# A change to a kernel

A Trainium2 kernel in raw Bass. Each change is traced through the code before it is run; then its result is given, and at the end why.

## The inputs

From the reference program:

~~~python
kernel_name = 'mk_gnn_ffn_d2_gnn_r8_1fa3ff'
~~~

The reference program's inputs, by name, type and shape:

~~~text
x: float32 [3750, 512]
src: int32 [60000]
dst: int32 [60000]
edge_type_8: int32 [60000]
edge_weight: float32 [60000]
L0_gnn_Wfc: float32 [8, 64, 512]
L0_gnn_Wa: float32 [8, 128]
L0_gnn_w1: float32 [256, 512]
L0_gnn_b1: float32 [256]
L0_gnn_w2: float32 [512, 256]
L0_gnn_b2: float32 [512]
L0_gnn_ln_g: float32 [512]
L0_gnn_ln_b: float32 [512]
L0_ffn_gate_weight: float32 [512, 16]
L0_ffn_w1: float32 [16, 512, 512]
L0_ffn_b1: float32 [16, 512]
L0_ffn_w2: float32 [16, 512, 512]
L0_ffn_b2: float32 [16, 512]
L1_gnn_W: float32 [512, 512]
L1_gnn_a_src: float32 [8, 64]
L1_gnn_a_dst: float32 [8, 64]
L1_gnn_et_emb: float32 [8, 8]
L1_gnn_ln_gamma: float32 [512]
L1_gnn_ln_beta: float32 [512]
L1_ffn_Wr: float32 [8, 512]
L1_ffn_br: float32 [8]
L1_ffn_W1: float32 [8, 512, 256]
L1_ffn_b1: float32 [8, 256]
L1_ffn_W2: float32 [8, 256, 512]
L1_ffn_b2: float32 [8, 512]
~~~

## The kernel

This version passes the check below. Parts that the changes do not touch are left out, as marked.

~~~python
from contextlib import ExitStack
import concourse.bass as bass
from concourse import mybir
F32 = mybir.dt.float32
BF16 = mybir.dt.bfloat16
I32 = mybir.dt.int32
ALU = mybir.AluOpType
ACT = mybir.ActivationFunctionType
AX = mybir.AxisListType.X
P = 128
N = 3750
D = 512
# ... lines 13 to 19 left out
J = GE // P
# ... lines 21 to 28 left out
GS = GC - 2 * TBLK
# ... lines 30 to 43 left out
SLOTS = 8
# ... lines 45 to 62 left out
CB = 6
# ... lines 64 to 88 left out
def setup(k):
    nc = k.nc
    with ExitStack() as ctx:
        sem = lambda n: nc.alloc_semaphore(name="setup_" + n)
# ... lines 93 to 147 left out
def front(k, name, layer, I, w_dram, a_src_dram, a_dst_dram):
    nc = k.nc
    slope = 0.01 if layer == 0 else 0.2
    with ExitStack() as ctx:
        sem = lambda n: nc.alloc_semaphore(name=name + n)
# ... lines 153 to 208 left out
        wa_ready, scored, s_copied, s_stored, scattered, table_ready = (
            sem("wa_ready"), sem("scored"), sem("s_copied"), sem("s_stored"), sem("scattered"), sem("table_ready"))
        z_ready, z_copied, z_stored = sem("z_ready"), sem("z_copied"), [sem(f"z_stored{u}") for u in range(2)]
        gathered = [sem(f"gathered{n}") for n in range(GS * J)]
# ... lines 213 to 227 left out
        block_cols = lambda g: slice(g * GE, (g + 1) * GE)
        picked_at = lambda i, j: slice((i * J + j) * P, (i * J + j + 1) * P)
        sums = [k.ps[n] for n in (7, 2, 3, 4, 1)]
        MP = -(-CL // 512)
        piece = lambda m: slice(m * 512, min(CL, (m + 1) * 512))
        turns_at = TURNS_AT[layer]
        turn_order = [turns_at[m] for m in sorted(turns_at)]
        with nc.Block() as block:
            @block.sync
            def _(sp):
                def load_x(b):
                    rows = I["x"] if layer == 0 else k.x_rows
                    last = NT // SBT - 1
                    full = SBT - 1 if layer == 0 and b == last else SBT
                    sp.dma_start(k.x[:, b * SBT:b * SBT + full, :],
                                 rows[b * SBT * P:(b * SBT + full) * P, :].rearrange("(t p) d -> p t d", p=P)).then_inc(x_loaded[b], 16)
                    if layer == 0 and b == last:
                        sp.wait_ge(x_padded, 1)
                        sp.dma_start(k.x[0:N - (NT - 1) * P, NT - 1, :], rows[(NT - 1) * P:N, :]).then_inc(x_loaded[b], 16)
                load_x(0)
                sp.dma_start(w[:, :, :], w_dram.rearrange("(c p) n -> p c n", p=P)).then_inc(loaded, 16)
                sp.dma_start(a_b[:, 0, :], a_src_dram.partition_broadcast(P)).then_inc(loaded, 16)
                sp.dma_start(a_b[:, 1, :], a_dst_dram.partition_broadcast(P)).then_inc(loaded, 16)
                for b in range(1, NT // SBT):
                    load_x(b)
                if layer == 0:
                    sp.dma_start(dst_i, I["dst_groups"]).then_inc(dst_loaded, 16)
                    sp.dma_start(src_i, I["src_list"].rearrange("(p n) -> p n", p=P)).then_inc(dst_loaded, 16)
                    sp.dma_start(k.src_groups[:, :], I["src_groups"]).then_inc(lists_loaded, 16)
                    sp.dma_start(k.src_chunks[:, :], I["src_chunks"]).then_inc(lists_loaded, 16)
                    sp.wait_ge(filled, 1)
                    fill = z[:, :, :].rearrange("p a d -> p (a d)")[:, 0:(EPAD + NPAD) * H // P // 5]
                    sp.dma_start(k.first_scores.rearrange("(p a r) h -> p a (r h)", p=P, a=5),
                                 fill.unsqueeze(1).to_broadcast([P, 5, (EPAD + NPAD) * H // P // 5])).then_inc(table_filled, 16)
                for c in range(CH):
                    rows = slice(c * H, (c + 1) * H)
                    if layer == 0:
                        sp.dma_start(wide[rows, :].bitcast(I32), I["dst_list"][c * CL:(c + 1) * CL + 2].partition_broadcast(H)).then_inc(wide_loaded, 16)
                    else:
                        sp.dma_start(wide[rows, 0:CL], I["weight_list"][c * CL:(c + 1) * CL].partition_broadcast(H)).then_inc(wide_loaded, 16)
                        sp.dma_start(e[rows, :].bitcast(I32), I["type_list"][c * CL:(c + 1) * CL].partition_broadcast(H)).then_inc(kinds_loaded, 16)
                if layer == 1:
                    sp.dma_start(et[:, :], I["et_by_kind"]).then_inc(kinds_loaded, 16)
                sp.wait_ge(s_copied, 2)
                sp.dma_start(k.src_scores.rearrange("(t p) h -> p t h", p=P), k.s_src[:, :, :]).then_inc(s_stored, 16)
                keys, tiles = (a.rearrange("(c f) -> c f", c=CH)[:, 0:S] for a in (k.src_key, k.src_tile))
                def load_rows(c):
                    if c >= 2:
                        sp.wait_ge(onehot_ready, (c - 1) * TBLK)
                    sp.dma_start(row_slots[c % 2][:, 0, :], keys[c].partition_broadcast(P)).then_inc(keys_loaded[c % 2], 16)
                    if c >= 2:
                        sp.wait_ge(mask_done, (c - 1) * TBLK)
                    sp.dma_start(row_slots[c % 2][:, 1, :], tiles[c].partition_broadcast(P)).then_inc(tiles_loaded[c % 2], 16)
                if layer == 1:
                    load_rows(0)
                for n in range(NT):
                    if layer == 0 and n == 4:
                        sp.wait_ge(parts_ready, 1)
                        sp.dma_start(k.src_key.rearrange("(p n) -> p n", p=P), split[:, 0, :]).then_inc(parts_stored, 16)
                        sp.dma_start(k.src_tile.rearrange("(p n) -> p n", p=P), split[:, 1, :]).then_inc(parts_stored, 16)
                    if layer == 0 and n == 10:
                        sp.wait_ge(parts_stored, 32)
                        load_rows(0)
                    sp.wait_ge(z_copied, n + 1)
                    sp.dma_start(k.z_rows.rearrange("(t p) d -> t p d", p=P)[n], z[:, n % 2, :]).then_inc(z_stored[n % 2], 16)
                sp.wait_ge(z_ready, NT)
                load_rows(1)
                load_rows(2)
                load_rows(3)
                if layer == 1:
                    sp.dma_start(bounds, k.run_bounds.rearrange("a p n -> p a n")).then_inc(bounds_loaded, 16)
                for c in range(4, CH):
                    load_rows(c)
                if layer == 0:
                    sp.wait_ge(bounds_ready, 4)
                    sp.dma_start(k.run_bounds.rearrange("a p n -> p a n"), bounds).then_inc(bounds_stored, 16)
            @block.gpsimd
            def _(pool):
                def pick(i):
                    for j in range(J):
# ... lines 308 to 313 stand in the diff
                    nc.gpsimd.memset(k.x[:, NT - 1, :], 0.0).then_inc(x_padded, 1)
                    nc.gpsimd.memset(z[:, :, :], -BIG).then_inc(filled, 1)
                    pool.wait_ge(lists_loaded, 32)
                if layer == 0:
                    pool.wait_ge(s_stored, 16)
                else:
                    pool.wait_ge(s_copied, 2)
                for i in range(PICKS_BEFORE[layer]):
                    pick(i)
                if layer == 0:
# ... lines 324 to 329 stand in the diff
                    pool.wait_ge(s_stored, 16)
                for i in range(PICKS_BEFORE[layer], GS):
                    pick(i)
            @block.vector
            def _(dve):
                v = nc.vector
                chain = Chain(dve, chain_sem)
                def stats(b):
                    dve.wait_ge(x_loaded[b], 32 if layer == 0 and b == NT // SBT - 1 else 16)
                    for j in range(SBT):
                        ins = v.bn_stats(bn[:, b % 2, j, :], k.x[:, b * SBT + j, :])
                    chain(ins)
                    for j in range(SBT):
                        ins = v.bn_aggr(k.mv[:, b * SBT + j, :], bn[:, b % 2, j, :])
                    ins.then_inc(var_ready, 1)
                def norm(b):
                    dve.wait_ge(std_ready, b + 1)
                    chain(v.reciprocal(k.rstd[:, b * SBT:(b + 1) * SBT], std[:, b * SBT:(b + 1) * SBT]))
                    for j in range(SBT):
                        n = b * SBT + j
                        if n >= 2:
                            dve.wait_ge(hn_turned, n - 1)
                        normalise(k, hn[:, n % 2, :], n).then_inc(hn_ready, 1)
                stats(0)
                stats(1)
                norm(0)
                dve.wait_ge(loaded, 48)
                prod = d[:, 0:KC * D].rearrange("p (c n) -> p c n", c=KC)
                for s in range(2):
                    chain(v.tensor_tensor(prod, w[:, :, :], a_b[:, s, :].unsqueeze(1).to_broadcast([P, KC, D]), ALU.mult))
                    ins = v.tensor_reduce(wa[:, :, s * H:(s + 1) * H], prod.rearrange("p c (h d) -> p c h d", h=H), AX, ALU.add)
                    if s == 0:
                        chain(ins)
                ins.then_inc(wa_ready, 1)
                for b in range(1, NT // SBT):
                    if b + 1 < NT // SBT:
                        stats(b + 1)
                    norm(b)
                dve.wait_ge(s_turned, NSG)
                scores = k.ps[5][:, 0:NT * 2 * H].rearrange("p (t s h) -> p t s h", t=NT, s=2)
                v.tensor_copy(k.s_src[:, :, :], scores[:, :, 0, :]).then_inc(s_copied, 1)
                v.tensor_copy(k.s_dst[:, :, :], scores[:, :, 1, :]).then_inc(s_copied, 1)
                dve.wait_ge(s_copied, 2)
                left = k.s_src[:, :, :]
                for part in range(3):
                    ins = v.tensor_copy(table[:, part], left)
                    if part < 2:
                        chain(ins)
                        chain(v.tensor_tensor(rest[:, :, :], left, table[:, part], ALU.subtract))
                        left = rest[:, :, :]
                ins.then_inc(table_ready, 1)
                dst = wide[:, :].bitcast(I32)
                def make_bounds(step):
                    if step == 0:
                        dve.wait_ge(wide_loaded, 16 * CH)
                        chain(v.tensor_tensor(bounds[:, PREV, :], dst[:, 0:CL], dst[:, 1:CL + 1], ALU.is_equal))
                    elif step == 1:
                        chain(v.tensor_tensor(bounds[:, NEXT, :], dst[:, 2:CL + 2], dst[:, 1:CL + 1], ALU.is_equal))
                    elif step == 2:
                        chain(v.tensor_tensor_scan(bounds[:, TO_FIRST, :], bounds[:, PREV, :], bounds[:, PREV, :], 1.0, ALU.min, ALU.min))
                    elif step == 3:
                        chain(v.tensor_tensor_scan(bounds[:, TO_LAST, ::-1], bounds[:, NEXT, ::-1], bounds[:, NEXT, ::-1], 1.0, ALU.min, ALU.min))
                    else:
                        v.tensor_scalar(bounds[:, step - 4, :], bounds[:, step - 4, :], 1.0, BIG, ALU.subtract, ALU.mult).then_inc(bounds_ready, 1)
                def count_ends(t):
                    chain(v.tensor_scalar(cmp[:, 0:NGR - 1], g256[:, 0:NGR - 1], incl[:, t:t + 1], 0.0, ALU.is_lt, ALU.add, accum_out=kt[:, t:t + 1]))
                def count_steps(t):
                    v.scalar_tensor_tensor(freed[0:1, 0:NGR], k.steps[0:1, 0:NGR], kg[0:1, t:t + 1], freed[0:1, 0:NGR], ALU.is_ge, ALU.add)
                    chain(v.scalar_tensor_tensor(ck, k.steps[:, :], kt[:, t:t + 1], ck, ALU.is_gt, ALU.add))
                if layer == 0:
                    dve.wait_ge(dst_loaded, 32)
                    v.tensor_copy(k.dst_groups[:, :], dst_i)
                    v.tensor_single_scalar(part_i[:, 0, :], src_i, P - 1, ALU.bitwise_and)
                    v.tensor_scalar(upper, src_i, float(HT * P), None, ALU.is_ge)
                    chain(v.tensor_single_scalar(part_i[:, 1, :], src_i, 7, ALU.logical_shift_right))
                    v.scalar_tensor_tensor(split[:, 0, :], upper, float(P), part_i[:, 0, :], ALU.mult, ALU.add)
                    chain(v.scalar_tensor_tensor(split[:, 1, :], upper, -float(HT), part_i[:, 1, :], ALU.mult, ALU.add))
                    dve.sem_inc(parts_ready, 1)
                    v.tensor_single_scalar(part_i[:, 0, :], dst_i, P - 1, ALU.bitwise_and)
                    chain(v.tensor_single_scalar(part_i[:, 1, :], dst_i, 7, ALU.logical_shift_right))
# ... lines 410 to 490 left out
            def _(pe):
# ... lines 492 to 559 left out
                def turn_block(m):
                    kind, n = turn_order[m]
                    if kind == "g":
                        for j in range(J):
                            pe.wait_ge(gathered[n * J + j], 16 * CH)
# ... lines 565 to 591 left out
            def _(act):
# ... lines 593 to 633 left out
                for m, (kind, n) in enumerate(turn_order):
                    if (kind, n) == ("d", 0):
                        act.wait_ge(scattered, 16 * NT)
# ... lines 637 to 696 left out
                far = scan(d, upto, True)
                chain(v.scalar_tensor_tensor(d[:, :], far, init[:, 0:1], d[:, :], ALU.add, ALU.max))
                if layer == 1:
                    chain(v.tensor_scalar(d[:, :], d[:, :], 0.0, None, ALU.max))
                for n in range(PIECES):
                    at = slice(n * PW, (n + 1) * PW)
                    v.tensor_tensor(e[:, at], e[:, at], d[:, at], ALU.subtract).then_inc(to_act, 1)
                ag = av.rearrange("p c g j h -> p (g j) c h")
                for n in range(TURNS):
                    dve.wait_ge(back_pe, n + 1)
                    v.tensor_copy(ag[:, n, :, :], k.ps[2 + n % TR][:, 0:P].rearrange("p (c h) -> p c h", c=CH)).then_inc(back_out, 1)
            @block.scalar
            def _(act):
                for n in range(PIECES):
                    at = slice(n * PW, (n + 1) * PW)
                    act.wait_ge(to_act, n + 1)
                    nc.scalar.activation(e[:, at], e[:, at], ACT.Exp).then_inc(from_act, 1)
            @block.tensor
            def _(pe):
                for n in range(3):
                    pe.wait_ge(to_pe, 2 * n + 1)
                    nc.tensor.matmul(k.ps[0][0:H, 0:2 * CH], k.head_sel[:, :], cc[:, n // 2, :, :].rearrange("p a c -> p (a c)"),
                                     start=True, stop=True).then_inc(from_pe, 1)
                    pe.wait_ge(to_pe, 2 * n + 2)
                    shifted = carry[:, 2:CH + 2] if n == 2 else carry[:, 0:CH]
                    nc.tensor.matmul(k.ps[1][:, 0:CH], k.head_sel_t[:, :], shifted, start=True, stop=True).then_inc(from_pe, 1)
                for n in range(TURNS):
                    if n % PT == 0:
                        pe.wait_ge(from_act, n // PT + 1)
                    if n >= TR:
                        pe.wait_ge(back_out, n - TR + 1)
                    nc.tensor.transpose(k.ps[2 + n % TR][:, 0:P], e[:, n * P:(n + 1) * P], k.ident[:, :]).then_inc(back_pe, 1)
def aggregate(k, name, layer):
    nc = k.nc
    with ExitStack() as ctx:
        sem = lambda n: nc.alloc_semaphore(name=name + n)
        sb = lambda n, s, d: ctx.enter_context(nc.sbuf_tensor(name + n, s, d))
        zg = sb("zg", [P, SLOTS, J, D], F32)
        msg = sb("msg", [P, MS, J * 2, HW], F32)
        onehot = sb("onehot", [P, OS - 1, J, P], F32)
        spare = [a[:, :, :].rearrange("p t h -> p (t h)")[:, 0:P] for a in (k.s_src, k.s_dst)]
        lanes_of = lambda m, j: onehot[:, m, j, :] if m < OS - 1 else spare[j]
        prepared, msg_ready, summed, evicted, cleared, chain_sem = (
            sem("prepared"), sem("msg_ready"), sem("summed"), sem("evicted"), sem("cleared"), sem("chain"))
        group_ready, slot_free = sem("group_ready"), sem("slot_free")
        gathered = [sem(f"gathered{r}") for r in range(SLOTS)]
        lanes = k.ps[4][:, 0:P]
        scale = [k.ps[5 + u][:, 0:J * H] for u in range(COEF)]
        zslots = zg[:, :, :, :].rearrange("p r j d -> p r (j d)")
        with nc.Block() as block:
            @block.scalar
            def _(act):
                def evict(n):
                    act.wait_ge(evicted, n + 1)
                    t = act.value_load(k.step_tile[0:1, bass.ds(n, 1)], min_val=0, max_val=NT - 1)
                    act.wait_ge(summed, n + (HEAD - 1))
                    nc.scalar.copy(k.acc_all[:, bass.ds(t * 2, 2), :], k.banks[:, bass.ds(((t + 1) & 1) * 2, 2), 0:HW]).then_inc(evicted, 1)
                def prepare(n):
                    if n >= COEF:
                        act.wait_ge(msg_ready, n)
                    g = act.value_load(k.step_group[0:1, bass.ds(n, 1)], min_val=0, max_val=NGR - 1)
                    act.wait_ge(summed, n + (HEAD - MS + 1))
                    coef = k.alpha[:, bass.ds(g * (J * H), J * H)]
                    nc.scalar.copy(msg[:, n % MS, :, HD:HW], coef.rearrange("p (u h) -> p u h", u=J * 2))
                    nc.scalar.copy(scale[n % COEF], coef).then_inc(prepared, 1)
                act.sem_inc(evicted, 1)
                act.sem_inc(msg_ready, 2)
                act.wait_ge(cleared, 1)
                prepare(0)
                prepare(1)
                for n in range(STEPS):
                    evict(n)
                    prepare(n + 2)
                evict(STEPS)
                act.wait_ge(summed, STEPS + HEAD)
                nc.scalar.copy(k.acc_all[:, NT * 2:, :], k.banks[:, (NT - 1) % 2 * 2:(NT - 1) % 2 * 2 + 2, 0:HW]).then_inc(evicted, 1)
                act.wait_ge(evicted, STEPS + 3)
            @block.gpsimd
            def _(pool):
                for g in range(NGR):
# ... lines 777 to 782 stand in the diff
                                                bass.IndirectOffsetOnAxis(k.src_groups[:, n:n + 1], 0)).then_inc(gathered[r], 16)
            @block.sync
            def _(sp):
                def free(n):
                    steps = sp.value_load(k.group_freed[0:1, n:n + 1], min_val=3, max_val=STEPS + 2)
                    sp.wait_ge(msg_ready, steps)
                    sp.sem_inc(slot_free, 1)
                for g in range(NGR):
                    sp.wait_ge(gathered[g % SLOTS], (g // SLOTS + 1) * (16 * J))
                    sp.sem_inc(group_ready, 1)
                    if AHEAD <= g < AHEAD + NGR - SLOTS:
                        free(g - AHEAD)
            @block.vector
            def _(dve):
                v = nc.vector
                v.memset(k.banks[:, 0:4, :], 0.0)
                v.tensor_copy(lanes, k.iota[:, :]).then_inc(cleared, 1)
                dve.wait_ge(cleared, 1)
                for n in range(STEPS):
                    m = n % MS
                    g = dve.value_load(k.step_group[0:1, n:n + 1], min_val=0, max_val=NGR - 1)
                    dve.wait_ge(summed, n + 1 + HEAD - OS)
                    for j in range(J):
                        v.tensor_scalar(lanes_of(n % OS, j), lanes, k.step_base[:, n:n + 1],
                                        k.dst_groups[:, bass.ds(g * J + j, 1)], ALU.add, ALU.is_equal)
                    dve.wait_ge(prepared, n + 1)
                    dve.wait_ge(group_ready, g + 1)
                    z = zslots[:, bass.ds(g & (SLOTS - 1), 1), :].rearrange("p a (u h d) -> p (a u) h d", h=H // 2, d=DH)
                    v.tensor_tensor(msg[:, m, :, 0:HD].rearrange("p u (h d) -> p u h d", d=DH), z,
                                    bcast_last(scale[n % COEF].rearrange("p (u h) -> p u h", u=J * 2), DH), ALU.mult).then_inc(msg_ready, 1)
                chain = Chain(dve, chain_sem)
                dve.wait_ge(evicted, STEPS + 3)
                den = k.acc_all[:, 2:, HD:HW]
                inv = k.den_inv[:, :].rearrange("p (u h) -> p u h", h=H // 2)
                if layer == 0:
                    chain(v.tensor_scalar(inv, den, 1e-30, None, ALU.max))
                else:
                    chain(v.tensor_scalar(inv, den, 1e-10, None, ALU.add))
                chain(v.reciprocal(k.den_inv[:, :], k.den_inv[:, :]))
            @block.tensor
            def _(pe):
                bank = lambda t, half: bass.ds((t & 1) * 2 + half, 1)
                def open_tile(t):
                    for half in range(2):
                        mm = nc.tensor.matmul(k.banks[:, bank(t, half), 510:512].rearrange("p a n -> p (a n)"), k.zero_bf[:, :], k.zero_bf[:, 0:2],
                                              start=True, stop=True, skip_group_check=True)
                    return mm
                pe.wait_ge(cleared, 1)
                pe.sem_inc(summed, HEAD)
                open_tile(0)
                for n in range(STEPS):
                    m = n % MS
                    t = pe.value_load(k.step_tile[0:1, n + LATE:n + LATE + 1], min_val=0, max_val=NT - 1)
                    pe.wait_ge(msg_ready, n + 3)
                    for j in range(J):
                        for half in range(2):
                            nc.tensor.matmul(k.banks[:, bank(t, half), 0:HW].rearrange("p a n -> p (a n)"), lanes_of(n % OS, j), msg[:, m, j * 2 + half, :],
                                             start=False, stop=True, skip_group_check=True)
                    pe.wait_ge(evicted, n + 3)
                    open_tile(t + 1).then_inc(summed, 1)
def node_sums(k, t, n):
    return k.acc_all[:, t * 2 + 2:(t + n) * 2 + 2, 0:HD]
def halves(a):
    return a.rearrange("p t (a n) -> p (t a) n", a=2)
def tile_moments(k, chain, mv, stat, src):
    v = k.nc.vector
    for j in range(TB):
        ins = v.bn_stats(stat[:, j, :], src[:, j, :])
    chain(ins)
    for j in range(TB):
        ins = v.bn_aggr(mv[:, j, :], stat[:, j, :])
    return ins
def add_branch(k, dve, chain, n, res, mv, std, std_ready, gain, offset):
    v = k.nc.vector
    for j in range(TB):
        ins = v.scalar_tensor_tensor(res[:, j, :], res[:, j, :], mv[:, j, 0:1], gain, ALU.subtract, ALU.mult)
    chain(ins)
    dve.wait_ge(std_ready, n + 1)
    chain(v.reciprocal(std, std))
    for j in range(TB):
# ... lines 863 to 882 left out
def finish_layer0(k, I):
    nc = k.nc
    name = "fin0_"
    with ExitStack() as ctx:
        sem = lambda n: nc.alloc_semaphore(name=name + n)
# ... lines 888 to 1091 left out
def finish_layer1(k, I):
    nc = k.nc
    name = "fin1_"
    with ExitStack() as ctx:
        sem = lambda n: nc.alloc_semaphore(name=name + n)
# ... lines 1097 to 1201 left out
def choose_tokens(k, I):
    nc = k.nc
    name = "choose_"
    with ExitStack() as ctx:
        sem = lambda n: nc.alloc_semaphore(name=name + n)
# ... lines 1207 to 1355 left out
def experts0(k, I):
# ... lines 1357 to 1359 left out
    U = 2
    with ExitStack() as ctx:
        sem = lambda n: nc.alloc_semaphore(name=name + n)
# ... lines 1363 to 1376 left out
        gathered = [sem(f"gathered{u}") for u in range(U)]
# ... lines 1378 to 1388 left out
        with nc.Block() as block:
# ... lines 1390 to 1401 left out
            def _(pool):
                def gather(n, u):
                    wait_here(pool, gather_tok_ready, n + 1, passed)
                    for q in range(Q0):
                        pool.indirect_dma_start(xg[:, u, q, :], None, k.hn_rows[:, :],
                                                bass.IndirectOffsetOnAxis(gather_tok[:, u, q:q + 1], 0)).then_inc(gathered[u], 16)
# ... lines 1408 to 1464 left out
            def _(pe):
                def turn(n, u, i, h_count):
                    pe.wait_ge(gathered[u], i * (16 * Q0) + 16 * Q0)
# ... lines 1468 to 1492 left out
def route1(k, I):
    nc = k.nc
    name = "route1_"
    with ExitStack() as ctx:
        sem = lambda n: nc.alloc_semaphore(name=name + n)
# ... lines 1498 to 1644 left out
def experts1(k, I):
    nc = k.nc
    name = "exp1_"
    with ExitStack() as ctx:
        sem = lambda n: nc.alloc_semaphore(name=name + n)
# ... lines 1650 to 1762 left out
def combine1(k, out):
    nc = k.nc
    name = "combine_"
    with ExitStack() as ctx:
        sem = lambda n: nc.alloc_semaphore(name=name + n)
# ... lines 1768 to 1772 left out
        gathered = [sem(f"gathered{j}") for j in range(CB)]
        R = NT // CB
        with nc.Block() as block:
            @block.vector
            def _(dve):
# ... lines 1778 to 1781 left out
                with dve.Fori(0, R) as i:
                    chain.enter(i, CB)
                    for j in range(CB):
                        xt = k.x[:, i * CB + j, :]
                        dve.wait_ge(gathered[j], i * 32 + 32)
# ... lines 1787 to 1791 left out
            def _(pool):
                with pool.Fori(0, R) as i:
                    for j in range(CB):
                        wait_here(pool, idx_ready, i * CB + (j + 1), passed)
                        for s in range(2):
                            pool.indirect_dma_start(yg[:, j, s, :], None, k.slot_out[:, :],
                                                    bass.IndirectOffsetOnAxis(idx[:, j, s:s + 1], 0)).then_inc(gathered[j], 16)
# ... lines 1799 to 1829 left out
        k.before = sb("before", [P, P], F32)
# ... lines 1831 to 1915 left out
    I = {n: nc.dram_tensor("in_" + n, v.shape, mb.dt.from_np(v.dtype), kind="ExternalInput").ap() for n, v in arrays.items()}
# ... lines 1917 to 1920 left out
~~~

## The check

Each version is built for the chip and then run in the instruction-level simulator with its race detector on. The run must end, and the outputs must be finite and agree with the reference within bounds. A version can fail by a data race, a semaphore race, a deadlock, NaN or inf, wrong values, a read of memory that it has not written, or a refusal by the build. The simulator fills memory that was never written with NaN and refuses most reads of bytes that still belong to an earlier tile. The race detector takes semaphore waits and drains, with what follows from them, as order. Queue order serves between TensorE's matmuls and transposes, except in the row-tile case below; on another engine it does not order a compute instruction's write after an earlier compute instruction's read, whatever the distance. It also counts as data races, when nothing orders them, two engines on one PSUM bank and 32-partition quadrant, reads included; two matmuls from different row tiles of one tiling mode into one bank and quadrant; and two Pool instructions in which different Q7 cores both read or both write the same 16 partitions, the cores being counted from each operand's start partition. A wait on an engine's compute instruction covers its earlier compute instructions. Most reads of SBUF or PSUM bytes last written under another tensor's name are refused, padding included.

## Change 1, to the kernel above

~~~diff
--- before.py
+++ after.py
@@ -308,6 +308,8 @@
                         for c in range(CH):
                             n = ((G0 + i) * J + j) * CH + c
                             at = (i * J + j) * P + c * H
+                            if c % 8 == 4:
+                                pool.wait_ge(gathered[i * J + j], 16 * c)
                             pool.indirect_dma_start(picked[:, at:at + H], None, k.src_scores[:, :],
                                                     bass.IndirectOffsetOnAxis(k.src_chunks[:, n:n + 1], 0)).then_inc(gathered[i * J + j], 16)
                 if layer == 0:
@@ -324,6 +326,8 @@
                     pool.wait_ge(first_ready, 1)
                     pool.wait_ge(table_filled, 16)
                 for n in range(NT):
+                    if n % 8 == 4:
+                        pool.wait_ge(scattered, 16 * n)
                     pool.indirect_dma_start(k.first_scores[:, :], bass.IndirectOffsetOnAxis(k.first_edge[:, n:n + 1], 0),
                                             k.s_dst[:, n, :], None).then_inc(scattered, 16)
                 if layer == 1:
@@ -777,6 +781,8 @@
                     r = g % SLOTS
                     if g >= SLOTS:
                         pool.wait_ge(slot_free, g - SLOTS + 1)
+                    if g % 4 == 3:
+                        pool.wait_ge(gathered[(g - 1) % SLOTS], (g - 1) // SLOTS * (16 * J) + 16 * J)
                     for j in range(J):
                         n = g * J + j
                         pool.indirect_dma_start(zg[:, r, j, :], None, k.z_rows[:, :],
~~~

### Trace

1. The hunks in order.
- Hunk 1, `front`, Pool `pick(i)`: before the gather of chunk `c` with `c % 8 == 4`, a wait `gathered[i * J + j] >= 16 * c`. Buffers near it: `picked`, `k.src_scores`, `k.src_chunks`.
- Hunk 2, `front`, Pool scatter loop: before scatter `n` with `n % 8 == 4`, a wait `scattered >= 16 * n`. Buffers near it: `k.first_scores`, `k.first_edge`, `k.s_dst`.
- Hunk 3, `aggregate`, Pool group loop: for `g % 4 == 3`, after the `slot_free` wait, a wait on `gathered[(g - 1) % SLOTS]`. No operand, shape, bank or address changes, and no wait is removed.

2. Sizes. `rows = slice(c * H, (c + 1) * H)` fills 128 partitions over CH chunks, and `at:at + H` fills P columns of `picked`. So CH * H = 128, and `H // 2` heads per half with `u=J * 2` halves fits H = 8, CH = 16. N = 3750 over P = 128 gives NT = 30. `spare` has two entries indexed by `j`, so J = 2. The constants themselves are left out, but the wait values below are formulas in them.

3. Hunk 1 by hand, i = 0, j = 0. c = 0..3 issue four gathers, each `.then_inc(gathered[0], 16)`. At c = 4 the wait is 64, exactly four full increments. c = 4..11 bring the issued total to 192, and at c = 12 the wait is 192. c = 12..15 end at 256, which PE's `pe.wait_ge(gathered[n * J + j], 16 * CH)` uses. For j = 1 the semaphore is `gathered[1]` and starts from zero.

4. Could increments from a later gather meet the wait at 64? The Trainium skill's DMA page warns that a count shared by DMAs in flight can be reached by pieces of a later one, and that only the full increment means landed. At the wait, only four gathers on that semaphore have been issued, and the fifth stands behind the wait in Pool's program. Their sum is 64, so every one must have landed. There is one semaphore per (i, j) in `range(GS * J)`, so another pick adds nothing.

5. Could hunk 1 hang Pool? The awaited increments come from DMAs already issued, with their source waits (`s_stored`, `lists_loaded`) passed earlier. They need no later Pool instruction and no action from PE. The wait finishes by itself.

6. Hunk 2: n = 4 waits for 64 after scatters 0..3; n = 12 for 192; n = 20 for 320; last n = 28 for 448 after 28 scatters. Scatters 28 and 29 bring the total to 480 = `16 * NT`, ACT's value. Printed increments of `scattered` are only this one. In flight at each wait are only scatters before n, so the threshold equals the total issued. The completion needs no engine; `first_ready` and `table_filled` were waited for before the loop. For layer 1 the front is entered with its own name for `sem`, and the same counts hold.

7. Hunk 3: g = 3 waits `gathered[2] >= 0 + 32`; group 2 has issued two gathers of 16. g = 7 waits `gathered[6] >= 32`. g = 11 has g - 1 = 10, slot 2, value 1 * 32 + 32 = 64; groups 2 and 10 issued 64 in all. Middle trip g = 19: group 18, slot 2, 2 * 32 + 32 = 96, groups 2, 10, 18. The index g - 1 never wraps below zero, since g is at least 3. The next issuer on that slot is group g + 7, behind this wait in Pool. The value is again the whole issued sum.

8. Does hunk 3 close a cycle with `slot_free`? SP waits for `gathered[g % SLOTS]` at `(g // SLOTS + 1) * (16 * J)`, then `free(g - AHEAD)` waits for `msg_ready`. Pool's new wait stands after its `slot_free` wait and needs only group g - 1, already issued. It delays group g until g - 1 has landed, without needing SP, DVE or ACT. No edge leads from that landing back to group g's issue, so no cycle forms.

9. Do SP's waits on the same semaphores turn loose? They are unchanged, and waiting does not alter the value. Delay of Pool's issue adds order only. Lines left out around `turn_block` and ACT cannot be read, yet added Pool order removes none of theirs.

10. Weighing: three sets of waits, each at the exact sum of issued increments, none dependent on later work. The riskiest is the slot-shared `gathered[(g - 1) % SLOTS]`, closed by `(g - 1) // SLOTS * (16 * J) + 16 * J` matching the issues so far. The forecast is a pass.

Verdict before the run: it passes the check (chance of passing: 96 in 100).

### Result

The version passed the check. It also gave the right result on a Trainium2 chip.

## Why change 1 passed

A near version failed with a semaphore race:

~~~text
SemaphoreRace: Pool (I-312) waits for semaphore $135 front0_gathered0 >= 96, which can be met by Pool (I-291) (incremented it to 16), Pool (I-294) (incremented it to 32), Pool (I-297) (incremented it to 48), Pool (I-300) (incremented it to 64), Pool (I-303) (incremented it to 80), Pool (I-306) (incremented it to 96) and also by Pool (I-294) (incremented it to 32), Pool (I-297) (incremented it to 48), Pool (I-300) (incremented it to 64), Pool (I-303) (incremented it to 80), Pool (I-306) (incremented it to 96), Pool (I-309) (incremented it to 112): on hardware the wait may pass after either.
~~~

From that version to this one:

~~~diff
--- before.py
+++ after.py
@@ -309,6 +309,6 @@
                             n = ((G0 + i) * J + j) * CH + c
                             at = (i * J + j) * P + c * H
-                            if c % 8 == 7:
-                                pool.wait_ge(gathered[i * J + j], 16 * (c - 1))
+                            if c % 8 == 4:
+                                pool.wait_ge(gathered[i * J + j], 16 * c)
                             pool.indirect_dma_start(picked[:, at:at + H], None, k.src_scores[:, :],
                                                     bass.IndirectOffsetOnAxis(k.src_chunks[:, n:n + 1], 0)).then_inc(gathered[i * J + j], 16)
@@ -327,6 +327,6 @@
                     pool.wait_ge(table_filled, 16)
                 for n in range(NT):
-                    if n % 8 == 7:
-                        pool.wait_ge(scattered, 16 * (n - 1))
+                    if n % 8 == 4:
+                        pool.wait_ge(scattered, 16 * n)
                     pool.indirect_dma_start(k.first_scores[:, :], bass.IndirectOffsetOnAxis(k.first_edge[:, n:n + 1], 0),
                                             k.s_dst[:, n, :], None).then_inc(scattered, 16)
@@ -782,6 +782,6 @@
                     if g >= SLOTS:
                         pool.wait_ge(slot_free, g - SLOTS + 1)
-                    if g % 2 == 1:
-                        pool.wait_ge(gathered[(g - 1) % SLOTS], (g - 1) // SLOTS * (16 * J) + 16)
+                    if g % 4 == 3:
+                        pool.wait_ge(gathered[(g - 1) % SLOTS], (g - 1) // SLOTS * (16 * J) + 16 * J)
                     for j in range(J):
                         n = g * J + j
~~~

The change could most easily have broken at a wait on a semaphore that several gathers in flight share. `if c % 8 == 4` with `pool.wait_ge(gathered[i * J + j], 16 * c)` keeps it right. At c = 4 exactly four gathers are issued, 4 * 16 = 64, so only all of them can meet the wait.

The near version waited at c = 7 for 16 * 6 = 96 with seven gathers issued, 112 in all. The message shows this: 96 can be met by I-291 to I-306, or by I-294 to I-309 without I-291.

The same difference stands in the other two hunks. The scatter wait was 16 * (n - 1) with n scatters issued, and is now 16 * n. The group wait stopped at + 16 of a group's two increments, and is now + 16 * J, the whole group. The message names only the first place; the other two follow from the code and were not reported.

The rule comes from the message: different sets of increments must not be able to meet one wait. The Trainium skill's DMA page gives the chip side: DMAs finish independently on up to 16 engines, and a later DMA's increments can fill the count for an earlier one. The near version on a chip: not run.

The trace in hindsight. The forecast was right, and steps 3 and 4 decided it: 64 equals the four increments issued, and 192 the twelve. Steps 6 and 7 recount correctly: 448 for 28 scatters, 64 at g = 11, 96 at g = 19.

Step 6 is loose: "`first_ready` and `table_filled` were waited for before the loop" holds for layer 0 only, since both are indented under `if layer == 0:`. The counts do not depend on them.

Step 2 rests on a guess: "`H // 2` heads per half" does not give H = 8, and the lines defining H and CH are left out. The thresholds are formulas, so the finding stands.

The result settles the doubts of steps 5 and 8 about a hang.

To carry over. When a wait is added between DMAs that share one semaphore, compare its threshold with the total of increments issued on that semaphore by then. A smaller value can be met by a set that lacks the earliest DMA, unless the increments that the wait does not count are ordered after those that it counts.
